# Edge phase: ordering of the carry, combine and edge-normalisation steps across ScalarE and VectorE

A Trainium2 kernel in raw Bass, reviewed for correctness before it was run.

## The reference

~~~python
import numpy as np
import jax
import jax.numpy as jnp
def _softmax(x, axis=-1):
    return jax.nn.softmax(x, axis=axis)
def _gelu(x):
    return jax.nn.gelu(x, approximate=True)
def _silu(x):
    return jax.nn.silu(x)
def _sigmoid(x):
    return jax.nn.sigmoid(x)
def _layernorm(x, axis=-1, eps=1e-05):
    m = jnp.mean(x, axis=axis, keepdims=True)
    v = jnp.var(x, axis=axis, keepdims=True)
    return (x - m) / jnp.sqrt(v + eps)
def _scatter_add(tgt, idx, src, axis=0):
    return tgt.at[idx].add(src)
def _segment_sum(src, seg, n):
    return jax.ops.segment_sum(src, seg, n)
kernel_name = 'mk_gnn_resnorm_d1_gnn_r64_321fbf'
def setup_inputs(seed: int=0):
    np.random.seed(seed)
    _w = jnp.asarray
    def _rec_inputs():
        import jax
        import jax.numpy as jnp
        _gk = jax.random.key(seed)
        x = -0.000202 + 1 * jax.random.normal(jax.random.fold_in(_gk, 1), (100000, 256), jnp.float32)
        src = jax.random.randint(jax.random.fold_in(_gk, 2), (25000,), 0, 100000, jnp.int32)
        dst = jnp.minimum((100000 * jax.random.uniform(jax.random.fold_in(_gk, 3), (25000,)) ** 2.0).astype(jnp.int32), 99999)
        _o = jnp.argsort(dst, stable=True)
        src = src[_o]
        dst = dst[_o]
        return (x, src, dst)
    x, src, dst = _rec_inputs()
    def _L0_gnn_setup():
        import jax, jax.numpy as jnp
        import numpy as np
        N_NODES = 25000
        N_EDGES = 6250
        D = 256
        key = jax.random.key(seed)
        k1, k2, k3, k4, k5 = jax.random.split(key, 5)
        feat = jax.random.normal(k1, (N_NODES, D), dtype=jnp.float32)
        src = jax.random.randint(k2, (N_EDGES,), 0, N_NODES, dtype=jnp.int32)
        dst = jax.random.randint(k3, (N_EDGES,), 0, N_NODES, dtype=jnp.int32)
        a = float(np.sqrt(6.0 / (D + D)))
        W1 = jax.random.uniform(k4, (D, D), minval=-a, maxval=a, dtype=jnp.float32)
        W2 = jax.random.uniform(k5, (D, D), minval=-a, maxval=a, dtype=jnp.float32)
        b = jnp.zeros((D,), dtype=jnp.float32)
        return {'feat': feat, 'W1': W1, 'W2': W2, 'b': b, 'src': src, 'dst': dst}
    _L0_gnn_all = _L0_gnn_setup()
    _L0_gnn_in = {k: v for k, v in _L0_gnn_all.items() if k in ('W1', 'W2', 'b')}
    del _L0_gnn_all
    return {'x': x, 'src': src, 'dst': dst, 'L0_gnn_W1': _L0_gnn_in['W1'], 'L0_gnn_W2': _L0_gnn_in['W2'], 'L0_gnn_b': _L0_gnn_in['b']}
def reference(x, src, dst, L0_gnn_W1, L0_gnn_W2, L0_gnn_b):
    import jax
    import jax.numpy as jnp
    def _L0_gnn_ref(feat, W1, W2, b, src, dst):
        import jax, jax.numpy as jnp
        import numpy as np
        N_NODES = 25000
        N_EDGES = 6250
        D = 256
        n = feat.shape[0]
        ones = jnp.ones(src.shape[0], dtype=feat.dtype)
        out_deg = jnp.maximum(jax.ops.segment_sum(ones, src, num_segments=n), 1.0)
        in_cnt = jax.ops.segment_sum(ones, dst, num_segments=n)
        t1 = feat @ W1
        msg = t1[src] + feat[src] * feat[dst] @ W2
        scale = jnp.sqrt(out_deg[src]) * jnp.sqrt(out_deg[dst])
        msg = msg / scale[:, None]
        agg = jax.ops.segment_sum(msg, dst, num_segments=n)
        embed = jnp.where(in_cnt[:, None] > 0, t1 + agg, jnp.zeros_like(t1))
        embed = embed + b
        embed = jax.nn.leaky_relu(embed, negative_slope=0.01)
        norm = jnp.linalg.norm(embed, axis=1, keepdims=True)
        embed = embed / jnp.maximum(norm, 1e-12)
        return embed
    x = _layernorm(x + _L0_gnn_ref(x, L0_gnn_W1, L0_gnn_W2, L0_gnn_b, src, dst), axis=-1)
    return x
_drawn_inputs = setup_inputs
def setup_inputs(seed=0):
    import zlib
    import numpy as np
    out = dict(_drawn_inputs(seed))
    spreads = {'L0_gnn_b': (0.0, 0.1)}
    factors = {}
    for name, (base, spread) in spreads.items():
        noise = np.random.default_rng([zlib.crc32(name.encode()), seed]).standard_normal(out[name].shape)
        drawn = base * np.exp(spread * noise) if base else spread * noise
        out[name] = jnp.asarray(drawn.astype(out[name].dtype))
    for name, factor in factors.items():
        out[name] = (out[name] * factor).astype(out[name].dtype)
    return out
~~~

## The kernel before

This version failed with a data race:

~~~text
PsumBankConflict: PSUM bank conflict (core 0): Activation READ(ps0) and the earlier DVE READ(ps0) both use PSUM bank 0, partitions 0-31, and nothing orders them: the earlier instruction is DVE instruction #2490 and engine Activation is only synchronized with DVE instructions through #2488. Two engines may not access one 2048-byte PSUM bank within the same 32-partition quadrant at the same time, reads included and whether or not their bytes overlap (here partitions 0-127 on DVE and 0-0 on Activation): the bank is one single-ported RAM per partition and the hardware does not arbitrate. On trn2 the NEFF runs to completion and NRT reports TRAINIUM_NC_ERROR_TYPE_PSUM_COLLISION (NRT_EXEC_COMPLETED_WITH_ERR, code 1004), a colliding read can return corrupted data and a colliding Activation or DVE write is mostly dropped; measured for every pairing of a PE write, an Activation read or write and a DVE read or write in one block, clean across quadrants and across banks. Order the two with a semaphore wait, or put them on different banks. (neuron-cc's scheduler fences such pairs, in a pass concourse does not run; Tile serializes the accesses to each PSUM bank.)
Prior Instruction I-3873 : DVE TensorTensor out=[dt.float32@ab_set+512:[[2048, 128], [1, 512]]] in=[dt.float32@ps0_set:[[512, 128], [1, 512]], dt.float32@xd_set:[[8192, 128], [1, 512]]] op=AluOpType.mult  update:S[s_ab]++1
[cut]
~~~

~~~python
def gnn_resnorm(nc, x, src, dst, w1, w2, b, out):
    from contextlib import ExitStack
    import concourse.bass as bass
    from concourse import mybir
    F32, F16, BF16, I32 = mybir.dt.float32, mybir.dt.float16, mybir.dt.bfloat16, mybir.dt.int32
    ALU = mybir.AluOpType
    ACT = mybir.ActivationFunctionType
    P = 128
    N, D = x.shape
    E = src.shape[0]
    KB = D // P
    TE = P - 1
    USED = -(-E // TE)
    PAIRS = -(-USED // 2)
    TILES = 2 * PAIRS
    TOP = P
    REST = TILES - TOP
    E_LAST = E - (USED - 1) * TE
    LO = 2 * P
    HI = -(-N // LO)
    TABLE = LO * HI
    PAD_SRC = TABLE - 1
    PAD_DST = 150000
    SKIP = 1 << 18
    LN_EPS = 1e-5
    SLOPE = 0.01
    assert PAD_SRC >= N and USED == TILES - 1
    R = 8
    NPE = 4
    ROWS = P * R
    CHUNKS = N // ROWS
    LEFT = N - CHUNKS * ROWS
    RL = 7
    PL = LEFT // RL
    STEPS = CHUNKS + 1
    NX = 6
    assert PL * RL == LEFT and PL <= P
    HT = 7
    HSTEPS = USED // HT
    HA, HB = NX, NX + (HSTEPS - NX) // NX * NX
    LK = 3
    GROUPS = TILES // LK
    LS = HSTEPS + 1
    LW = LS + 4
    LA = LW
    LB = LA + (STEPS - 1 - LA) // NX * NX
    SA = 3
    SB = SA + (STEPS - 3 - SA) // NX * NX
    assert HSTEPS * HT == USED - 1 and GROUPS * LK == TILES and GROUPS % NX == 0 and GROUPS + LS <= STEPS
    KP = 16
    K = 2 * KP
    EP = 4
    EA = 8
    EB = EA + (PAIRS - 1 - EA) // EP * EP
    LAG = KP + 2
    GB = LAG + (PAIRS - LAG) // KP * KP
    x_chunks = x[0:CHUNKS * ROWS, :].rearrange("(c p r) d -> c p (r d)", p=P, r=R)
    o_chunks = out[0:CHUNKS * ROWS, :].rearrange("(c p r) d -> c p (r d)", p=P, r=R)
    x_left = x[CHUNKS * ROWS:N, :].rearrange("(p r) d -> p (r d)", r=RL)
    o_left = out[CHUNKS * ROWS:N, :].rearrange("(p r) d -> p (r d)", r=RL)
    table = nc.dram_tensor("degree_root_table", (TABLE, 1), F32).ap()
    keys = nc.dram_tensor("edge_keys", (TILES * P,), F32).ap()
    ctx = ExitStack()
    with ctx:
        def sb(name, shape, dt=F32):
            return ctx.enter_context(nc.sbuf_tensor(name, shape, dt))
        def pb(name, shape, dt=F32):
            return ctx.enter_context(nc.psum_tensor(name, shape, dt))
        def sem(name):
            return ctx.enter_context(nc.semaphore(name))
        def sems(name, n):
            return [sem(f"{name}{k}") for k in range(n)]
        ident = sb("ident", [P, P])
        iota_i = sb("iota_i", [P, HI], I32)
        iota_h = sb("iota_h", [P, HI], F16)
        w_sb = sb("w_sb", [P, 2, KB, D])
        ones3 = sb("ones3", [3, P], BF16)
        eps = sb("eps", [P, 1])
        bb = sb("bb", [P, D])
        cst = sb("cst", [P, 1, D])
        csq = sb("csq", [P, D])
        cn = sb("cn", [P, 4])
        split_f = sb("split_f", [1, 2, 2, D])
        split_h = sb("split_h", [1, 3, 2, D], BF16)
        cb3 = sb("cb3", [3, 2, D], BF16)
        rows_i = sb("rows_i", [P, 3, 2, P], I32)
        rows_f = sb("rows_f", [P, 3, 2, P])
        rows_k = sb("rows_k", [P, 2, P])
        cols = sb("cols", [P, 3, TILES])
        cols_i = sb("cols_i", [P, 2, TILES], I32)
        hilo_i = sb("hilo_i", [P, 2, 2, TILES], I32)
        hilo = sb("hilo", [P, 2, 2, TILES])
        tix_f = sb("tix_f", [P, TILES, 2])
        tix = sb("tix", [P, TILES, 2], I32)
        same = sb("same", [P, TILES])
        rix_f = sb("rix_f", [P, TILES, 2])
        rix = sb("rix", [P, TILES + K, 2], I32)
        weight = sb("weight", [P, TILES])
        oh_lo = sb("oh_lo", [P, HT, LO], F16)
        oh_hi = sb("oh_hi", [P, HT, HI], F16)
        root = sb("root", [P, 2, HI])
        xy = sb("xy", [P, NX, R, D])
        bst = sb("bst", [P, 2, R, 6])
        mv = sb("mv", [P, NX, R, 2])
        std = sb("std", [P, NX, R])
        rstd = sb("rstd", [P, NX, R])
        nmr = sb("nmr", [P, NX, R])
        lk_ix = sb("lk_ix", [P, NX, LK, 2], I32)
        lk_v = sb("lk_v", [P, NX, LK, 2])
        lk_p = sb("lk_p", [P, LK])
        xs = sb("xs", [P, K, D])
        xd = sb("xd", [P, K, D])
        gix = sb("gix", [P, K, 2], I32)
        six = sb("six", [P, 4, 2, 1], I32)
        kr = sb("kr", [P, 4, 2, P])
        match = sb("match", [P, 2, 2, P])
        ab = sb("ab", [P, 2, 2, 2, D])
        abt = sb("abt", [P, 2, 2, KB, P])
        z = sb("z", [P, 2, 2, D])
        lr = sb("lr", [P, 2, 2, D])
        sq = sb("sq", [P, D])
        ss = sb("ss", [P, 4, 2])
        nrm = sb("nrm", [P, 4, 2])
        nrc = sb("nrc", [P, 4, 2])
        unit = sb("unit", [P, 4, 2])
        y = sb("y", [P, 4, 2, D])
        est = sb("est", [P, 2, 2, 6])
        emv = sb("emv", [P, 4, 2, 2])
        esd = sb("esd", [P, 4, 2])
        ers = sb("ers", [P, 4, 2])
        enm = sb("enm", [P, 4, 2])
        ps = [pb(f"ps{k}", [P, 512]) for k in range(8)]
        hist = ps[0:2]
        ps_c = (ps[2:4], ps[4:6])
        ps_s = ps[0:2]
        ps_x = ps[2:4]
        ps_e = ps[4:6]
        s_zero = sem("s_zero")
        s_ident = sem("s_ident")
        s_iota = sem("s_iota")
        s_go = sem("s_go")
        s_rows = sem("s_rows")
        s_bias = sem("s_bias")
        s_w = sem("s_w")
        s_setup = sem("s_setup")
        s_leakyb = sem("s_leakyb")
        s_rows_f = sem("s_rows_f")
        s_keys = sem("s_keys")
        s_cols = sem("s_cols")
        s_csq = sem("s_csq")
        s_split = sem("s_split")
        s_cb3 = sem("s_cb3")
        s_indices = sem("s_indices")
        s_onehot = sem("s_onehot")
        s_hist = sem("s_hist")
        s_clip = sem("s_clip")
        s_root = sem("s_root")
        s_table = sem("s_table")
        s_load = sems("s_load", NX)
        s_store = sems("s_store", NX)
        s_added = sem("s_added")
        s_added_pe = sem("s_added_pe")
        s_bst = sem("s_bst")
        s_var = sem("s_var")
        s_std = sem("s_std")
        s_recip = sem("s_recip")
        s_rstd = sem("s_rstd")
        s_normed = sem("s_normed")
        s_lkix = sem("s_lkix")
        s_lk = sems("s_lk", NX)
        s_lkp = sem("s_lkp")
        s_weight = sem("s_weight")
        s_gix = sem("s_gix")
        s_rowsin = sems("s_rowsin", 4)
        s_kr = sems("s_kr", 4)
        s_match = sem("s_match")
        s_sum = sem("s_sum")
        s_carry = sem("s_carry")
        s_ab = sem("s_ab")
        s_abt_ps = sem("s_abt_ps")
        s_abt = sem("s_abt")
        s_emb = sem("s_emb")
        s_z = sem("s_z")
        s_leaky = sem("s_leaky")
        s_sq = sem("s_sq")
        s_norm = sem("s_norm")
        s_clamp = sem("s_clamp")
        s_unit = sem("s_unit")
        s_y = sem("s_y")
        s_est = sem("s_est")
        s_evar = sem("s_evar")
        s_esd = sem("s_esd")
        s_ers = sem("s_ers")
        s_enm = sem("s_enm")
        s_done = sem("s_done")
        s_scat = sems("s_scat", 4)
        block = ctx.enter_context(nc.Block())
        def lap(n, k, i, off):
            return (n // k) * i + off // k
        def past(i, off, k):
            return off >= k or not isinstance(i, int)
        def parts(c):
            return (PL, RL) if isinstance(c, int) and c == CHUNKS else (P, R)
        def dense_steps(eng, step, last):
            for c in range(HA):
                step(0, c, c)
            with eng.Fori(0, (HB - HA) // NX) as i:
                for u in range(NX):
                    step(i, HA + u, None)
            for c in range(HB, LA):
                step(0, c, c)
            with eng.Fori(0, (LB - LA) // NX) as i:
                for u in range(NX):
                    step(i, LA + u, None)
            for c in range(LB, last):
                step(0, c, c)
        def pair_steps(eng, step, last):
            for q in range(EA):
                step(0, q, q)
            with eng.Fori(0, (EB - EA) // EP) as i:
                for u in range(EP):
                    step(i, EA + u, None)
            for q in range(EB, last):
                step(0, q, q)
        def runs(q, behind):
            return q is None or 0 <= q - behind < PAIRS
        @block.sync
        def _(sp):
            def load(i, off):
                c, slot = NX * i + off, off % NX
                pc, rc = parts(c)
                if past(i, off, NX):
                    sp.wait_ge(s_store[slot], 16 * lap(NX, NX, i, off))
                sp.dma_start(xy[0:pc, slot, 0:rc, :].rearrange("p r d -> p (r d)"),
                             x_left if pc == PL else x_chunks[c]).then_inc(s_load[slot], 16)
            def store(i, off):
                c, slot = NX * i + off, off % NX
                pc, rc = parts(c)
                sp.wait_ge(s_normed, c + 1)
                sp.dma_start(o_left if pc == PL else o_chunks[c],
                             xy[0:pc, slot, 0:rc, :].rearrange("p r d -> p (r d)")).then_inc(s_store[slot], 16)
            def load_keys(i, off):
                q = EP * i + off
                if past(i, off, 4):
                    sp.wait_ge(s_match, q - 3)
                sp.dma_start(kr[:, off % 4, :, :].rearrange("p t e -> p (t e)"),
                             keys[bass.ds(q * 2 * P, 2 * P)].rearrange("(o e) -> o e", o=1).to_broadcast([P, 2 * P])
                             ).then_inc(s_kr[off % 4], 16)
            sp.dma_start(bb[:, :], b.rearrange("(o d) -> o d", o=1).to_broadcast([P, D])).then_inc(s_bias, 16)
            sp.wait_ge(s_zero, 1)
            for k, (vec, on) in enumerate(((src, 0), (dst, 0), (dst, 1))):
                def overlapping(first, tiles, width):
                    return bass.AP(tensor=vec.tensor, offset=first * TE - 1 + on, ap=[[TE, tiles], [1, width]])
                sp.dma_start(rows_i[0:1, k, 0, 1 - on:P],
                             vec[0:P - 1 + on].rearrange("(o e) -> o e", o=1)).then_inc(s_rows, 16)
                sp.dma_start(rows_i[1:P, k, 0, :], overlapping(1, TOP - 1, P)).then_inc(s_rows, 16)
                sp.dma_start(rows_i[0:REST - 2, k, 1, :], overlapping(TOP, REST - 2, P)).then_inc(s_rows, 16)
                sp.dma_start(rows_i[REST - 2:REST - 1, k, 1, 0:E_LAST + 1 - on],
                             overlapping(USED - 1, 1, E_LAST + 1 - on)).then_inc(s_rows, 16)
            for c in range(3):
                load(0, c)
            sp.dma_start(w_sb[:, 0, :, :], w1.rearrange("(k p) n -> p k n", p=P)).then_inc(s_w, 16)
            sp.dma_start(w_sb[:, 1, :, :], w2.rearrange("(k p) n -> p k n", p=P)).then_inc(s_w, 16)
            sp.wait_ge(s_split, 1)
            for k in range(3):
                sp.dma_start(cb3[k:k + 1, :, :].rearrange("p v d -> p (v d)"),
                             split_h[0:1, k, :, :].rearrange("p v d -> p (v d)")).then_inc(s_cb3, 16)
            sp.wait_ge(s_rows_f, 2)
            sp.dma_start(keys[0:TOP * P].rearrange("(t e) -> t e", e=P), rows_k[:, 0, :]).then_inc(s_keys, 16)
            sp.dma_start(keys[TOP * P:TILES * P].rearrange("(t e) -> t e", e=P), rows_k[0:REST, 1, :]).then_inc(s_keys, 16)
            for c in range(SA):
                load(0, c + 3)
                if c >= 1:
                    store(0, c - 1)
            with sp.Fori(0, (SB - SA) // NX) as i:
                for u in range(NX):
                    load(i, SA + u + 3)
                    store(i, SA + u - 1)
            for c in range(SB, STEPS + 1):
                if c + 3 < STEPS:
                    load(0, c + 3)
                store(0, c - 1)
            sp.wait_ge(s_keys, 32)
            for q in range(EP):
                load_keys(0, q)
            with sp.Fori(0, PAIRS // EP - 1) as i:
                for u in range(EP):
                    load_keys(i, EP + u)
            for q in range(PAIRS // EP * EP, PAIRS):
                load_keys(0, q)
        @block.gpsimd
        def _(pool):
            nc.gpsimd.memset(rows_i[:, 0, :, :], PAD_SRC)
            nc.gpsimd.memset(rows_i[:, 1, :, :], PAD_DST)
            nc.gpsimd.memset(rows_i[:, 2, :, :], PAD_DST + 1)
            nc.gpsimd.memset(ones3[:, :], 1.0)
            nc.gpsimd.memset(eps[:, :], LN_EPS)
            nc.gpsimd.memset(ident[:, :], 0.0).then_inc(s_zero, 1)
            pool.wait_ge(s_zero, 1)
            nc.gpsimd.affine_select(out=ident[:, :], in_=ident[:, :], compare_op=ALU.not_equal, fill=1.0,
                                    base=0, pattern=[[-1, P]], channel_multiplier=1).then_inc(s_ident, 1)
            nc.gpsimd.iota(iota_i[:, :], pattern=[[1, HI]], base=0, channel_multiplier=0).then_inc(s_iota, 1)
            nc.gpsimd.memset(rix[:, TILES:TILES + K, :], SKIP)
            nc.gpsimd.memset(lk_v[:, :, :, :], 1.0)
            nc.gpsimd.memset(xs[:, :, :], 0.0)
            nc.gpsimd.memset(xd[:, :, :], 0.0).then_inc(s_zero, 1)
            def gather(i, off):
                p = KP * i + off
                pool.wait_ge(s_gix, p + 1)
                for h in range(2):
                    slot = 2 * (off % KP) + h
                    ring = (2 * off + h) % 4
                    if past(i, off, 2):
                        pool.wait_ge(s_rowsin[ring], 32 * lap(K, 4, i, 2 * off + h))
                    pool.sem_inc(s_go)
                    for k, buf in enumerate((xs, xd)):
                        nc.gpsimd.indirect_dma_start(
                            buf[:, slot, :], None, x,
                            bass.IndirectOffsetOnAxis(ap=gix[:, slot, k:k + 1], axis=0),
                            bounds_check=last_row, oob_is_err=False).then_inc(s_rowsin[ring], 16)
            def look_up(i, off):
                g, slot = NX * i + off, off % NX
                pool.wait_ge(s_lkix, g + 1)
                pool.sem_inc(s_go)
                for j in range(LK):
                    for k in range(2):
                        nc.gpsimd.indirect_dma_start(
                            lk_v[:, slot, j, k:k + 1], None, table,
                            bass.IndirectOffsetOnAxis(ap=lk_ix[:, slot, j, k:k + 1], axis=0),
                            bounds_check=last_entry, oob_is_err=False).then_inc(s_lk[slot], 16)
            def scatter(i, off):
                p, slot = KP * i + off, off % 4
                pool.wait_ge(s_done, p + 1)
                pool.sem_inc(s_go)
                for h in range(2):
                    nc.gpsimd.indirect_dma_start(
                        out, bass.IndirectOffsetOnAxis(ap=six[:, slot, h, 0:1], axis=0), y[:, slot, h, :], None,
                        bounds_check=last_row, oob_is_err=False).then_inc(s_scat[slot], 16)
            last_entry = pool.to_reg(TABLE - 1)
            last_row = pool.to_reg(N - 1)
            pool.wait_ge(s_zero, 2)
            for p in range(KP):
                gather(0, p)
            pool.wait_ge(s_table, 16 * 2)
            with pool.Fori(0, GROUPS // NX) as i:
                for u in range(NX):
                    look_up(i, u)
            for p in range(KP, LAG):
                gather(0, p)
            for slot in range(NX):
                pool.wait_ge(s_store[slot], 16 * (-(-(STEPS - slot) // NX)))
            with pool.Fori(0, (GB - LAG) // KP) as i:
                for u in range(KP):
                    gather(i, LAG + u)
                    scatter(i, LAG + u - LAG)
            for p in range(GB, PAIRS + LAG):
                if p < PAIRS:
                    gather(0, p)
                scatter(0, p - LAG)
            for slot in range(4):
                pool.wait_ge(s_scat[slot], 32 * (-(-(PAIRS - slot) // 4)))
        @block.scalar
        def _(act):
            act.wait_ge(s_leakyb, 1)
            nc.scalar.activation(csq[:, :], cst[:, 0, :], ACT.Square, accum_out=cn[:, 0:1]).then_inc(s_csq, 1)
            act.wait_ge(s_csq, 1)
            nc.scalar.activation(cn[:, 1:2], cn[:, 0:1], ACT.Sqrt).then_inc(s_csq, 1)
            def dense_std(i, off):
                c, slot = NX * i + off, off % NX
                pc, rc = parts(c)
                act.wait_ge(s_var, c + 1)
                nc.scalar.activation(std[0:pc, slot, 0:rc], mv[0:pc, slot, 0:rc, 1], ACT.Sqrt,
                                     bias=eps[0:pc, :]).then_inc(s_std, 1)
            def dense_norm(i, off):
                c, slot = NX * i + off, off % NX
                pc, rc = parts(c)
                act.wait_ge(s_rstd, c + 1)
                for r in range(rc):
                    xc = ps_c[off % 2][r // 2][0:pc, r % 2 * D:(r % 2 + 1) * D] if r < NPE else xy[0:pc, slot, r, :]
                    last = nc.scalar.activation(xy[0:pc, slot, r, :], xc, ACT.Identity,
                                                scale=rstd[0:pc, slot, r:r + 1], bias=nmr[0:pc, slot, r:r + 1])
                last.then_inc(s_normed, 1)
            def dense_step(i, off, c):
                if c is None or 1 <= c:
                    dense_norm(i, off - 1)
                if c == LS:
                    act.wait_ge(s_clip, 1)
                    nc.scalar.activation(root[:, :, :], root[:, :, :], ACT.Sqrt).then_inc(s_root, 1)
                    act.wait_ge(s_root, 1)
                    for m in range(2):
                        act.dma_start(table[m * P * HI:(m + 1) * P * HI, :].rearrange("(l h) o -> l (h o)", h=HI),
                                      root[:, m, :]).then_inc(s_table, 16)
                if c is None or c < STEPS:
                    dense_std(i, off)
            dense_steps(act, dense_step, STEPS + 1)
            def carry(i, off):
                t, ring = 2 * EP * i + off, off % 2
                act.wait_ge(s_sum, t + 1)
                act.wait_ge(s_rowsin[(off + 1) % 4], 32 * (lap(2 * EP, 4, i, off + 1) + 1))
                nc.scalar.activation(xs[0:1, bass.ds((t + 1) % K, 1), :].rearrange("p o d -> p (o d)"),
                                     ps_s[off // 2 % 2][0:1, ring * D:(ring + 1) * D], ACT.Copy).then_inc(s_carry, 1)
            def operands(i, off):
                t = 2 * EP * i + off
                act.wait_ge(s_abt_ps, t + 1)
                if past(i, off, 2):
                    act.wait_ge(s_emb, t - 1)
                nc.scalar.activation(abt[:, off % 2, :, :, :].rearrange("p m k e -> p (m k e)"), ps_x[off % 2][:, :],
                                     ACT.Copy).then_inc(s_abt, 1)
            def product(i, off):
                q, slot = EP * i + off, off % 2
                act.wait_ge(s_emb, 2 * q + 2)
                if past(i, off, 2):
                    act.wait_ge(s_leaky, q - 1)
                nc.scalar.activation(z[:, slot, :, :].rearrange("p h d -> p (h d)"), ps_e[slot][:, :],
                                     ACT.Copy).then_inc(s_z, 1)
            def norms(i, off):
                q, slot = EP * i + off, off % 4
                act.wait_ge(s_leaky, q + 1)
                for h in range(2):
                    if h == 1:
                        act.wait_ge(s_sq, 2 * q + 1)
                    nc.scalar.activation(sq[:, :], lr[:, off % 2, h, :], ACT.Square,
                                         accum_out=ss[:, slot, h:h + 1]).then_inc(s_sq, 1)
                act.wait_ge(s_sq, 2 * q + 2)
                nc.scalar.activation(nrm[:, slot, :], ss[:, slot, :], ACT.Sqrt).then_inc(s_norm, 1)
            def edge_std(i, off):
                q, slot = EP * i + off, off % 4
                act.wait_ge(s_evar, q + 1)
                nc.scalar.activation(esd[:, slot, :], emv[:, slot, :, 1], ACT.Sqrt, bias=eps[:, :]).then_inc(s_esd, 1)
            def edge_norm(i, off):
                q, slot = EP * i + off, off % 4
                act.wait_ge(s_enm, q + 1)
                for h in range(2):
                    last = nc.scalar.activation(y[:, slot, h, :], y[:, slot, h, :], ACT.Identity,
                                                scale=ers[:, slot, h:h + 1], bias=enm[:, slot, h:h + 1])
                last.then_inc(s_done, 1)
            def pair_step(i, off, q):
                if runs(q, 1):
                    operands(i, 2 * (off - 1))
                if runs(q, 0):
                    carry(i, 2 * off)
                if runs(q, 1):
                    operands(i, 2 * (off - 1) + 1)
                if runs(q, 5):
                    edge_norm(i, off - 5)
                if runs(q, 0) and (q is None or q < PAIRS - 1):
                    carry(i, 2 * off + 1)
                if runs(q, 2):
                    norms(i, off - 2)
                if runs(q, 4):
                    edge_std(i, off - 4)
                if runs(q, 1):
                    product(i, off - 1)
            pair_steps(act, pair_step, PAIRS + 5)
        @block.vector
        def _(dve):
            done = [0]
            def setup(ins):
                done[0] += 1
                ins.then_inc(s_setup, 1)
                dve.wait_ge(s_setup, done[0])
            dve.wait_ge(s_bias, 16)
            nc.vector.scalar_tensor_tensor(out=cst[:, 0, :], in0=bb[:, :], scalar=SLOPE, in1=bb[:, :],
                                           op0=ALU.mult, op1=ALU.max).then_inc(s_leakyb, 1)
            dve.wait_ge(s_leakyb, 1)
            dve.wait_ge(s_iota, 1)
            setup(nc.vector.tensor_copy(iota_h[:, :], iota_i[:, :]))
            dve.wait_ge(s_rows, 12 * 16)
            nc.vector.tensor_copy(rows_f[:, :, :, :], rows_i[:, :, :, :]).then_inc(s_rows_f, 1)
            dve.wait_ge(s_rows_f, 1)
            dve.wait_ge(s_csq, 2)
            setup(nc.vector.tensor_scalar(cn[:, 2:3], cn[:, 1:2], 1e-12, None, ALU.max))
            setup(nc.vector.reciprocal(cn[:, 3:4], cn[:, 2:3]))
            setup(nc.vector.tensor_scalar(cst[:, 0, :], cst[:, 0, :], cn[:, 3:4], None, ALU.mult))
            setup(nc.vector.tensor_copy(split_f[:, 0, 0, :], cst[0:1, 0, :]))
            setup(nc.vector.tensor_copy(split_f[:, 0, 1, :], bb[0:1, :]))
            setup(nc.vector.tensor_copy(split_h[:, 0, :, :], split_f[:, 0, :, :]))
            setup(nc.vector.tensor_tensor(split_f[:, 1, :, :], split_f[:, 0, :, :], split_h[:, 0, :, :], ALU.subtract))
            setup(nc.vector.tensor_copy(split_h[:, 1, :, :], split_f[:, 1, :, :]))
            setup(nc.vector.tensor_tensor(split_f[:, 0, :, :], split_f[:, 1, :, :], split_h[:, 1, :, :], ALU.subtract))
            nc.vector.tensor_copy(split_h[:, 2, :, :], split_f[:, 0, :, :]).then_inc(s_split, 1)
            setup(nc.vector.tensor_copy(rows_k[:, :, 1:P], rows_f[:, 1, :, 1:P]))
            nc.vector.tensor_copy(rows_k[:, :, 0:1], rows_f[:, 1, :, P - 1:P]).then_inc(s_rows_f, 1)
            dve.wait_ge(s_cols, 6)
            setup(nc.vector.tensor_copy(cols[:, 0:2, :].rearrange("p k t -> p (k t)"), ps[6][:, 0:2 * TILES]))
            setup(nc.vector.tensor_copy(cols[:, 2, :], ps[7][:, 0:TILES]))
            setup(nc.vector.memset(cols[0:1, 0, :], float(PAD_SRC)))
            setup(nc.vector.tensor_copy(cols_i[:, :, :], cols[:, 0:2, :]))
            setup(nc.vector.tensor_scalar(hilo_i[:, 0, :, :], cols_i[:, :, :], LO - 1, None, ALU.bitwise_and))
            setup(nc.vector.tensor_scalar(hilo_i[:, 1, :, :], cols_i[:, :, :], LO.bit_length() - 1, None, ALU.logical_shift_right))
            setup(nc.vector.tensor_copy(hilo[:, :, :, :], hilo_i[:, :, :, :]))
            setup(nc.vector.tensor_tensor(same[:, :], cols[:, 1, :], cols[:, 2, :], ALU.is_equal))
            setup(nc.vector.memset(same[0:1, :], 1.0))
            setup(nc.vector.tensor_copy(rix_f[:, :, 0], cols[:, 0, :]))
            setup(nc.vector.scalar_tensor_tensor(out=rix_f[:, :, 1], in0=same[:, :], scalar=float(SKIP),
                                                 in1=cols[:, 1, :], op0=ALU.mult, op1=ALU.add))
            setup(nc.vector.tensor_copy(rix[:, 0:TILES, :], rix_f[:, :, :]))
            nc.vector.tensor_copy(gix[:, :, :], rix[:, 0:K, :]).then_inc(s_gix, KP)
            for k in range(2):
                setup(nc.vector.scalar_tensor_tensor(out=tix_f[:, :, k], in0=hilo[:, 0, k, :], scalar=float(HI),
                                                     in1=hilo[:, 1, k, :], op0=ALU.mult, op1=ALU.add))
            setup(nc.vector.tensor_copy(tix[:, :, :], tix_f[:, :, :]))
            def one_hots(i, off, k):
                c = NX * i + off
                t = HT * c + k
                if past(i, off, 1):
                    dve.wait_ge(s_hist, t - HT + 1)
                nc.vector.tensor_scalar(oh_lo[:, k, :], iota_h[:, 0:LO], hilo[:, 0, 0, bass.ds(t, 1)], None,
                                        ALU.is_equal)
                nc.vector.tensor_scalar(oh_hi[:, k, :], iota_h[:, :], hilo[:, 1, 0, bass.ds(t, 1)], None,
                                        ALU.is_equal).then_inc(s_onehot, 1)
            def look_up_indices(i, off):
                g, slot = NX * i + off, off % NX
                nc.vector.tensor_copy(lk_ix[:, slot, :, :], tix[:, bass.ds(g * LK, LK), :]).then_inc(s_lkix, 1)
            def edge_weight(i, off):
                g, slot = NX * i + off, off % NX
                dve.wait_ge(s_lk[slot], 32 * LK * (lap(NX, NX, i, off) + 1))
                nc.vector.tensor_tensor(lk_p[:, :], lk_v[:, slot, :, 0], lk_v[:, slot, :, 1], ALU.mult).then_inc(s_lkp, 1)
                return g
            def edge_weight_end(g):
                dve.wait_ge(s_lkp, g + 1)
                nc.vector.reciprocal(weight[:, bass.ds(g * LK, LK)], lk_p[:, :]).then_inc(s_weight, 1)
            def dense_step(i, off, c):
                n, slot = NX * i + off, off % NX
                pc, rc = parts(n)
                counting = c is None and off < LA or c is not None and c < HSTEPS
                if c is None or c < STEPS:
                    dve.wait_ge(s_load[slot], 16 * (lap(NX, NX, i, off) + 1))
                    nc.vector.tensor_tensor(xy[0:pc, slot, NPE:rc, :], xy[0:pc, slot, NPE:rc, :],
                                            cst[0:pc, :, :].to_broadcast([pc, rc - NPE, D]), ALU.add).then_inc(s_added, 1)
                if counting:
                    for k in range(HT):
                        one_hots(i, off, k)
                if c == HSTEPS:
                    one_hots(0, c, 0)
                if c == LS:
                    dve.wait_ge(s_hist, USED)
                    nc.vector.tensor_scalar(root[:, 0, :], hist[0][:, 0:HI], 1.0, None, ALU.max)
                    nc.vector.tensor_scalar(root[:, 1, :], hist[1][:, 0:HI], 1.0, None, ALU.max).then_inc(s_clip, 1)
                weigh = c is None and off >= LA or c is not None and LW <= c < LW + GROUPS
                if weigh:
                    g = edge_weight(i, off - LW)
                if c is None and off >= LA or c is not None and LS <= c < LS + GROUPS:
                    look_up_indices(i, off - LS)
                if c is None or c < STEPS:
                    dve.wait_ge(s_added_pe, n + 1)
                    for r in range(rc):
                        if r == NPE:
                            dve.wait_ge(s_added, n + 1)
                        xc = ps_c[off % 2][r // 2][0:pc, r % 2 * D:(r % 2 + 1) * D] if r < NPE else xy[0:pc, slot, r, :]
                        last = nc.vector.bn_stats(bst[0:pc, off % 2, r, :], xc)
                    last.then_inc(s_bst, 1)
                if weigh:
                    edge_weight_end(g)
                if c is None or 1 <= c <= STEPS:
                    before = (off - 1) % NX
                    pb_, rb = parts(n - 1)
                    dve.wait_ge(s_std, n)
                    nc.vector.reciprocal(rstd[0:pb_, before, 0:rb], std[0:pb_, before, 0:rb]).then_inc(s_recip, 1)
                if c is None or c < STEPS:
                    dve.wait_ge(s_bst, n + 1)
                if c is None or 1 <= c <= STEPS:
                    dve.wait_ge(s_recip, n)
                    nc.vector.scalar_tensor_tensor(
                        out=nmr[0:pb_, before, 0:rb], in0=mv[0:pb_, before, 0:rb, 0], scalar=-1.0,
                        in1=rstd[0:pb_, before, 0:rb], op0=ALU.mult, op1=ALU.mult).then_inc(s_rstd, 1)
                if c is None or c < STEPS:
                    for r in range(rc):
                        last = nc.vector.bn_aggr(mv[0:pc, slot, r, :], bst[0:pc, off % 2, r, :])
                    last.then_inc(s_var, 1)
            dense_steps(dve, dense_step, max(STEPS, LW + GROUPS - 1) + 1)
            def match_keys(i, off):
                q, slot = EP * i + off, off % 2
                dve.wait_ge(s_kr[off % 4], 16 * (lap(EP, 4, i, off) + 1))
                if past(i, off, 2):
                    dve.wait_ge(s_sum, 2 * q - 2)
                for h in range(2):
                    last = nc.vector.tensor_scalar(
                        match[:, slot, h, :], kr[:, off % 4, h, :], cols[:, 1, bass.ds(2 * q + h, 1)],
                        weight[:, bass.ds(2 * q + h, 1)], ALU.is_equal, ALU.mult)
                last.then_inc(s_match, 1)
            def combine(i, off):
                q, slot = EP * i + off, off % 2
                dve.wait_ge(s_sum, 2 * q + 2)
                if past(i, off, 2):
                    dve.wait_ge(s_abt_ps, 2 * q - 2)
                sums = ps_s[slot][:, :].rearrange("p (h d) -> p h d", h=2)
                xds = xd[:, bass.ds((2 * q) % K, 2), :]
                nc.vector.tensor_tensor(ab[:, slot, 0, :, :], sums, xds, ALU.add)
                nc.vector.tensor_tensor(ab[:, slot, 1, :, :], sums, xds, ALU.mult).then_inc(s_ab, 1)
            def leaky(i, off):
                q, slot = EP * i + off, off % 2
                dve.wait_ge(s_z, q + 1)
                nc.vector.scalar_tensor_tensor(
                    out=lr[:, slot, :, :].rearrange("p h d -> p (h d)"), in0=z[:, slot, :, :].rearrange("p h d -> p (h d)"),
                    scalar=SLOPE, in1=z[:, slot, :, :].rearrange("p h d -> p (h d)"), op0=ALU.mult,
                    op1=ALU.max).then_inc(s_leaky, 1)
            def pair_step(i, off, q):
                n = EP * i + off
                if runs(q, 0):
                    combine(i, off)
                if runs(q, 3):
                    dve.wait_ge(s_norm, n - 2)
                    nc.vector.tensor_scalar(nrc[:, (off - 3) % 4, :], nrm[:, (off - 3) % 4, :], 1e-12, None,
                                            ALU.max).then_inc(s_clamp, 1)
                if runs(q, 5):
                    dve.wait_ge(s_esd, n - 4)
                    nc.vector.reciprocal(ers[:, (off - 5) % 4, :], esd[:, (off - 5) % 4, :]).then_inc(s_ers, 1)
                if runs(q, 3):
                    dve.wait_ge(s_clamp, n - 2)
                    nc.vector.reciprocal(unit[:, (off - 3) % 4, :], nrc[:, (off - 3) % 4, :]).then_inc(s_unit, 1)
                if runs(q, 5):
                    dve.wait_ge(s_ers, n - 4)
                    nc.vector.scalar_tensor_tensor(
                        out=enm[:, (off - 5) % 4, :], in0=emv[:, (off - 5) % 4, :, 0], scalar=-1.0,
                        in1=ers[:, (off - 5) % 4, :], op0=ALU.mult, op1=ALU.mult).then_inc(s_enm, 1)
                if runs(q, 2):
                    leaky(i, off - 2)
                if runs(q, 3):
                    m, slot = n - 3, (off - 3) % 4
                    if past(i, off, 7):
                        dve.wait_ge(s_scat[slot], 32 * lap(EP, 4, i, off - 3))
                    nc.vector.tensor_copy(six[:, slot, :, :], rix[:, bass.ds(2 * m, 2), 1:2])
                    dve.wait_ge(s_unit, m + 1)
                    for h in range(2):
                        last = nc.vector.scalar_tensor_tensor(
                            out=y[:, slot, h, :], in0=lr[:, (off - 3) % 2, h, :], scalar=unit[:, slot, h:h + 1],
                            in1=xd[:, bass.ds((2 * m + h) % K, 1), :].rearrange("p o d -> p (o d)"),
                            op0=ALU.mult, op1=ALU.add)
                    last.then_inc(s_y, 1)
                if runs(q, -1):
                    match_keys(i, off + 1)
                if runs(q, 3):
                    dve.wait_ge(s_y, m + 1)
                    for h in range(2):
                        last = nc.vector.bn_stats(est[:, (off - 3) % 2, h, :], y[:, slot, h, :])
                    last.then_inc(s_est, 1)
                    dve.wait_ge(s_est, m + 1)
                    if q is None or m + KP < PAIRS:
                        nc.vector.tensor_copy(gix[:, bass.ds((2 * m) % K, 2), :],
                                              rix[:, bass.ds(2 * m + K, 2), :]).then_inc(s_gix, 1)
                    for h in range(2):
                        last = nc.vector.bn_aggr(emv[:, slot, h, :], est[:, (off - 3) % 2, h, :])
                    last.then_inc(s_evar, 1)
            dve.wait_ge(s_weight, GROUPS)
            setup(nc.vector.memset(weight[0:1, :], 1.0))
            match_keys(0, 0)
            pair_steps(dve, pair_step, PAIRS + 5)
        @block.tensor
        def _(pe):
            pe.wait_ge(s_rows_f, 1)
            pe.wait_ge(s_ident, 1)
            for k in range(3):
                bank, at = (ps[6], k * TILES) if k < 2 else (ps[7], 0)
                nc.tensor.transpose(bank[:, at:at + TOP], rows_f[:, k, 0, :], ident[:, :]).then_inc(s_cols, 1)
                nc.tensor.transpose(bank[:, at + TOP:at + TILES], rows_f[0:REST, k, 1, :],
                                    ident[0:REST, 0:REST]).then_inc(s_cols, 1)
            def count_sources(i, off, k, first=False, last=False):
                t = HT * (NX * i + off) + k
                pe.wait_ge(s_onehot, t + 1)
                for m in range(2):
                    ins = nc.tensor.matmul(hist[m][:, 0:HI], oh_lo[:, k, m * P:(m + 1) * P], oh_hi[:, k, :],
                                           start=first, stop=last)
                ins.then_inc(s_hist, 1)
            def dense_step(i, off, c):
                n, slot = NX * i + off, off % NX
                pc, rc = parts(n)
                if c == 0:
                    pe.wait_ge(s_cb3, 48)
                if c is None or c < STEPS:
                    pe.wait_ge(s_load[slot], 16 * (lap(NX, NX, i, off) + 1))
                    if past(i, off, 2):
                        pe.wait_ge(s_normed, n - 1)
                    for r in range(NPE):
                        acc = ps_c[off % 2][r // 2][0:pc, r % 2 * D:(r % 2 + 1) * D]
                        nc.tensor.matmul(acc, ident[0:pc, 0:pc], xy[0:pc, slot, r, :], start=True, stop=False)
                        last = nc.tensor.matmul(acc, ones3[:, 0:pc], cb3[:, 0, :], start=False, stop=True)
                    last.then_inc(s_added_pe, 1)
                if c is None and off < LA or c is not None and c < HSTEPS:
                    for k in range(HT):
                        count_sources(i, off, k, first=(c == 0 and k == 0))
                if c == HSTEPS:
                    count_sources(0, c, 0, last=True)
            dense_steps(pe, dense_step, STEPS)
            def sum_edges(i, off):
                t, slot, half = 2 * EP * i + off, off // 2 % 2, off % 2
                if half == 0:
                    pe.wait_ge(s_match, EP * i + off // 2 + 1)
                    if past(i, off, 4):
                        pe.wait_ge(s_ab, EP * i + off // 2 - 1)
                pe.wait_ge(s_rowsin[off % 4], 32 * (lap(2 * EP, 4, i, off) + 1))
                if past(i, off, 1):
                    pe.wait_ge(s_carry, t)
                nc.tensor.matmul(ps_s[slot][:, half * D:(half + 1) * D], match[:, slot, half, :],
                                 xs[:, bass.ds(t % K, 1), :].rearrange("p o d -> p (o d)"), start=True,
                                 stop=True).then_inc(s_sum, 1)
            def transposes(i, off):
                t, slot, half = 2 * EP * i + off, off // 2 % 2, off % 2
                if half == 0:
                    pe.wait_ge(s_ab, EP * i + off // 2 + 1)
                if past(i, off, 2):
                    pe.wait_ge(s_abt, t - 1)
                for m in range(2):
                    for k in range(KB):
                        at = (m * KB + k) * P
                        last = nc.tensor.transpose(ps_x[half][:, at:at + P], ab[:, slot, m, half, k * P:(k + 1) * P],
                                                   ident[:, :])
                last.then_inc(s_abt_ps, 1)
            def products(i, off):
                t, slot, half = 2 * EP * i + off, off // 2 % 2, off % 2
                pe.wait_ge(s_abt, t + 1)
                if half == 0 and past(i, off, 4):
                    pe.wait_ge(s_z, EP * i + off // 2 - 1)
                acc = ps_e[slot][:, half * D:(half + 1) * D]
                for m in range(2):
                    for k in range(KB):
                        nc.tensor.matmul(acc, abt[:, half, m, k, :], w_sb[:, m, k, :],
                                         start=(m == 0 and k == 0), stop=False)
                nc.tensor.matmul(acc, ones3[:, :], cb3[:, 1, :], start=False, stop=True).then_inc(s_emb, 1)
            def pair_step(i, off, q):
                if runs(q, 1):
                    transposes(i, 2 * (off - 1))
                if runs(q, 0):
                    sum_edges(i, 2 * off)
                if runs(q, 1):
                    transposes(i, 2 * (off - 1) + 1)
                    products(i, 2 * (off - 1))
                if runs(q, 0):
                    sum_edges(i, 2 * off + 1)
                if runs(q, 1):
                    products(i, 2 * (off - 1) + 1)
            pe.wait_ge(s_w, 32)
            pe.wait_ge(s_zero, 2)
            pe.wait_ge(s_clip, 1)
            pe.wait_ge(s_normed, STEPS)
            pair_steps(pe, pair_step, PAIRS + 1)
_INS = ['x', 'src', 'dst', 'L0_gnn_W1', 'L0_gnn_W2', 'L0_gnn_b']
_OUTS = [((100000, 256), 'float32')]
def kernel(**inputs):
    import numpy as _np
    import concourse.bacc as _bacc
    from concourse import mybir as _mybir
    from concourse.bass_utils import run_bass_kernel_spmd as _run
    nc = _bacc.Bacc("TRN2", target_bir_lowering=False, num_devices=1)
    arrays, args = {}, []
    for name in _INS:
        a = _np.ascontiguousarray(inputs[name])
        arrays[f"in_{name}_dram"] = a
        args.append(nc.dram_tensor(f"in_{name}_dram", a.shape, _mybir.dt.from_np(a.dtype), kind="ExternalInput").ap())
    for i, (shape, dtype) in enumerate(_OUTS):
        dt = _mybir.dt.from_np(_np.dtype(dtype))
        args.append(nc.dram_tensor(f"out_{i}_dram", shape, dt, kind="ExternalOutput").ap())
    gnn_resnorm(nc, *args)
    r = _run(nc, [arrays], core_ids=[0])
    got = tuple(r.results[0][f"out_{i}_dram"] for i in range(len(_OUTS)))
    return got[0]
~~~

## The change

The edge phase sums weighted source rows per 127-edge tile in `ps_s`. ScalarE carries row 0 of each sum into the next tile, and VectorE combines the sums with the gathered destination rows. The change makes `combine` wait until both carries of its pair have read the bank, so ScalarE and VectorE never read one PSUM bank together. To keep the pipeline moving, `combine` goes behind `leaky` on VectorE, and `edge_norm` goes behind the second carry on ScalarE. The last pair has only one carry, so its wait is `2 * PAIRS - 1`.

~~~diff
--- before.py
+++ after.py
@@ -440,16 +440,16 @@
                 if runs(q, 0):
                     carry(i, 2 * off)
                 if runs(q, 1):
                     operands(i, 2 * (off - 1) + 1)
-                if runs(q, 5):
-                    edge_norm(i, off - 5)
                 if runs(q, 0) and (q is None or q < PAIRS - 1):
                     carry(i, 2 * off + 1)
                 if runs(q, 2):
                     norms(i, off - 2)
                 if runs(q, 4):
                     edge_std(i, off - 4)
+                if runs(q, 5):
+                    edge_norm(i, off - 5)
                 if runs(q, 1):
                     product(i, off - 1)
             pair_steps(act, pair_step, PAIRS + 5)
         @block.vector
@@ -578,11 +578,12 @@
                     last = nc.vector.tensor_scalar(
                         match[:, slot, h, :], kr[:, off % 4, h, :], cols[:, 1, bass.ds(2 * q + h, 1)],
                         weight[:, bass.ds(2 * q + h, 1)], ALU.is_equal, ALU.mult)
                 last.then_inc(s_match, 1)
-            def combine(i, off):
+            def combine(i, off, carried):
                 q, slot = EP * i + off, off % 2
                 dve.wait_ge(s_sum, 2 * q + 2)
+                dve.wait_ge(s_carry, carried)
                 if past(i, off, 2):
                     dve.wait_ge(s_abt_ps, 2 * q - 2)
                 sums = ps_s[slot][:, :].rearrange("p (h d) -> p h d", h=2)
                 xds = xd[:, bass.ds((2 * q) % K, 2), :]
@@ -596,10 +597,8 @@
                     scalar=SLOPE, in1=z[:, slot, :, :].rearrange("p h d -> p (h d)"), op0=ALU.mult,
                     op1=ALU.max).then_inc(s_leaky, 1)
             def pair_step(i, off, q):
                 n = EP * i + off
-                if runs(q, 0):
-                    combine(i, off)
                 if runs(q, 3):
                     dve.wait_ge(s_norm, n - 2)
                     nc.vector.tensor_scalar(nrc[:, (off - 3) % 4, :], nrm[:, (off - 3) % 4, :], 1e-12, None,
                                             ALU.max).then_inc(s_clamp, 1)
@@ -615,8 +614,10 @@
                         out=enm[:, (off - 5) % 4, :], in0=emv[:, (off - 5) % 4, :, 0], scalar=-1.0,
                         in1=ers[:, (off - 5) % 4, :], op0=ALU.mult, op1=ALU.mult).then_inc(s_enm, 1)
                 if runs(q, 2):
                     leaky(i, off - 2)
+                if runs(q, 0):
+                    combine(i, off, 2 * PAIRS - 1 if q == PAIRS - 1 else 2 * n + 2)
                 if runs(q, 3):
                     m, slot = n - 3, (off - 3) % 4
                     if past(i, off, 7):
                         dve.wait_ge(s_scat[slot], 32 * lap(EP, 4, i, off - 3))
~~~

## The check

The check is the build for the chip, then a run in the instruction-level simulator with its race detector on. The run must end, and the outputs must be finite and agree with the reference within bounds. The ways it can end:

A. it passes
B. a data race: two accesses to the same memory (SBUF, PSUM or DRAM) that nothing orders, a PSUM bank conflict among them
C. a semaphore race: a wait that different increments can meet, or an increment or clear that is not ordered with a wait and can change what the wait sees
D. deadlock or hang: instructions wait on each other for ever, whether the build finds the cycle, the simulator stops, or the run times out
E. NaN or inf turns up in an output or on the way
F. wrong values: finite, but they differ from the reference by more than the check allows
G. a read of memory that was never written or still holds another tile's data, or an access out of bounds
H. the build refuses the kernel: no space, an operand or instruction that the hardware rules do not allow, or a check of the builder such as low-precision accumulation
I. the chip stops the program with an error

## The review, before the run

Constants: USED=197, TILES=198, PAIRS=99, EA=8, EB=96 (22 trips of 4), KP=16, K=32, LAG=18, GB=98. The earlier report was for pair 0, so the rest of the edge phase is judged by reading alone.

**Banks ps0/ps1 (`ps_s`), highest risk.** PE writes, ScalarE `carry` reads row 0, VectorE `combine` reads everything. The Trainium skill's PSUM page says that two engines reading one bank and quadrant at once collide.
- `carry(2q)` against PE's second half: `pe.wait_ge(s_carry, t)` with t=2q+1.
- `carry(2q+1)` against `combine(q)`: `dve.wait_ge(s_carry, carried)` with 2q+2.
- Reuse by pair q+2: `sum_edges(2q+4)` waits `s_ab` ≥ q+1. `carry(2q+4)` follows through `s_sum`.

All three pairings are closed.

**Count of `s_carry`.** Pairs 0..97 give 196 and pair 98 gives one, so 197 in total. Pair 98 is in the unrolled tail, where `q == PAIRS - 1` selects 197. Loop trips cover q=8..95, where 2n+2 is always reached.

**Deadlock, the place that deserves the least trust.** VectorE step q now waits on ScalarE step q, and the reverse.
- ScalarE up to `carry(2q+1)` needs `operands` (PE), `s_sum` and, for the next tile's gathered rows, `s_rowsin`. PE step q needs `combine(q-1)`, `match_keys(q)` and `carry(2q-1)`, all from step q-1, plus `operands` and `carry(2q)` from this step.
- VectorE before `combine(q)` needs norms(q-3), edge_std(q-5) and product(q-2), all in ScalarE step q-1.
- After the carry, ScalarE needs leaky(q-2) and enm(q-5). VectorE now issues both before `combine(q)`.
- edge_std(q-4) needs `s_evar` from VectorE step q-1.

There is no cycle. Leaving `edge_norm` before the carry would still work, since enm(q-5) also precedes `combine`.

**Pool.** y(q-3) waits for scatter(q-7). In Pool's order that follows gather(q+11), which needs the `gix` copy of VectorE step q-2. edge_norm(q-7) is in ScalarE step q-2. Safe.

**Other buffers in flight.**
- `ab`: `s_abt_ps` ≥ 2q-2. `abt`: `s_emb` ≥ t-1. `ps_x`: `s_abt` ≥ t-1. `ps_e`: `s_z` ≥ q-1. Each matches a depth of two.
- `z`/`lr`: `s_leaky` ≥ q-1. leaky(q) comes a step after the wait for norms(q-2).
- `ers`/`enm` ring of four: edge_norm(m) moved later within ScalarE step m+5. The overwrite is in VectorE step m+9, normally after `s_norm` ≥ m+7, which ScalarE step m+8 raises. In the tail steps 102 and 103, the wait in step 101 already covers edge_norm(93) and edge_norm(94).
- `xs`/`xd`: the next gather waits `s_gix`, raised after `s_est`, so after the sum, the combine and y.
- `six`/`y`: `s_scat` ≥ 32·(m//4), with one scatter pair in flight per semaphore.
- `gix` copies in the loop run to m=92, reading `rix` up to 218 of 230 columns, which are initialised to SKIP.

**Semaphore races.** `s_carry` has one incrementing engine. Each `s_rowsin` ring admits one tile at a time (two DMAs, 32).

**DRAM.** Scatters wait for all dense stores. Only the last edge of a destination has a valid row, so rows are distinct. Two scatters do run unordered on `out`, which matters only if the detector treats an indirect write as the whole tensor.

**Values.** Key column 0 is the tile's last destination, matching partition 0 of the next tile, with weight 1. (x_d+S)W1 + (S·x_d)W2 + b equals the reference. Padding rows stay finite and are skipped by the bounds check. Each group in `ps_e` and `ps_s` finishes before the next `start=True` in its bank.

**Build.** The change adds only one wait and reorders calls, so no new operand form appears.

Chances: A 81%, B 8%, C 2%, D 2%, E 1%, F 4%, G 1%, H 0.5%, I 0.5%.
Forecast: A.

## The result

The version passed the check.

## Why

The printed failure settles which accesses were unordered. ScalarE read partition 0 of `ps0` (`carry`) with nothing ordering it against the second instruction of `combine`, whose `op=AluOpType.mult` reads all of `ps0`. The operands `ab_set+512` and `xd_set` without an offset mean slot 0 and `(2q) % K` = 0. This fits pair 0. Reading the earlier ScalarE order narrows it further. There, `edge_norm(q-5)` stood before `carry(2q+1)` and waited for `s_enm`, which VectorE raised only after `combine(q)`. That ordered pairs 5 to 97 by accident and left only pairs 0 to 4 open.

**The bank now.** For the odd carry, `dve.wait_ge(s_carry, carried)` with 2q+2 puts `combine(q)` after both of its pair's carries. For the even carry, the second half on PE waits `pe.wait_ge(s_carry, t)` with t=2q+1. PE reuses the bank only after `pe.wait_ge(s_ab, EP * i + off // 2 - 1)`, which for pair q+2 is `s_ab` ≥ q+1.

**The count.** ScalarE issues two carries for pairs 0 to 97 and one for pair 98: 2·98 + 1 = 197. The last wait is `2 * PAIRS - 1` = 197. With 2n+2 = 198 there, `combine(98)` would wait for ever. Loop trips cover q = 8 to 95, so `q` is `None` only where 2n+2 is right.

**The order of issue.** The wait alone, put into the earlier order, would close a cycle at q=5.
- On ScalarE, `edge_norm(0)` stood before `carry(11)`. On VectorE, `combine(5)` stood before the instruction that raises `s_enm` for pair 0.
- `combine(5)` would wait for `s_carry` ≥ 12, which `carry(11)` raises.
- `edge_norm(0)` would wait for `s_enm` ≥ 1, behind `combine(5)`.

The change breaks this on both sides: `edge_norm` follows the second carry, and `combine` follows the `enm` instruction and `leaky`. By reading, either move alone also breaks the cycle; neither single move, nor the wait without a move, was run.

**No new cycle.** Before `combine(q)`, VectorE needs norms(q-3), edge_std(q-5) and product(q-2), all in ScalarE step q-1. Up to `carry(2q+1)`, ScalarE needs the transposes of pair q-1, the sums of pair q and, through `s_rowsin`, the gathered rows of pair q+1. PE supplies the first two from `combine(q-1)`, `match_keys(q)`, gathered rows and earlier ScalarE instructions. On Pool, gather(q+1) waits for a `gix` copy of VectorE step q-12 at the latest and stands behind scatter(q-18). What follows the carry on ScalarE needs leaky(q-2) and enm(q-5), which VectorE issues before `combine(q)`, and `s_evar` from step q-1.

**Rings of four.** `edge_norm(m)` still lies in ScalarE step m+5. VectorE overwrites `ers` and `enm` in step m+9, behind `dve.wait_ge(s_esd, n - 4)`. That value needs edge_std(m+4), in ScalarE step m+8. `y` is rewritten only after its scatter.

The pass shows that the whole kernel is free of reported races, ends, and agrees with the reference on these inputs. It does not show how much slack each ring has, nor what the two moves do to the run time.

## On a chip

By the Trainium skill's PSUM page, the collision reported earlier is a real chip error that can return corrupted data, and the new wait orders that pair whatever the engine speeds. Among the points open on a chip are the error of ScalarE's table-based Sqrt against this check's bounds, and the scatters into `out` that may be in flight together; they rely on distinct valid rows, which the code's `same`/`SKIP` indices provide. No chip run is shown.

## The review in hindsight

The forecast was right. The deciding step was the walk through both engines' orders: "After the carry, ScalarE needs leaky(q-2) and enm(q-5). VectorE now issues both before `combine(q)`", together with the count of 197 carries.

Two places were thinner than they could be. The review states "The earlier report was for pair 0" without showing it; the slot and `xd_set` offset in the tool text, with the accidental ordering through `s_enm` from q=5 on, would have established it. The same observation shows why at least one of the calls had to move: by reading, the wait in the earlier order would deadlock at q=5. The review notes only that leaving `edge_norm` where it was would still work.

For the `ers`/`enm` ring it argued through `s_norm`, with a special case for steps 102 and 103. The wait directly before the overwrite, `dve.wait_ge(s_esd, n - 4)`, covers every step. The 8% left on B had no named PSUM pair behind it, only the scatters on `out`, which the run did not flag.

## What to carry to other kernels

Two engines that only read one PSUM bank in the same 32-partition quadrant still need an order between them, as the failed run showed. When a new wait makes engine X follow engine Y, list what Y waits for before the awaited increment, and check that whatever part of it depends on X, directly or through a third engine, is issued by X before the new wait. Then count the increments to the last trip, since a skipped one there, like the missing carry of the last pair, needs its own wait value.
